# Start-up of the macaron kernel: weight ternarisation through ScalarE Sign, reordered first layernorms and down projection, first softplus through the decay banks, early up-projections

A Trainium2 kernel in raw Bass, reviewed for correctness before it was run.

## The reference

~~~python
import numpy as np
import jax
import jax.numpy as jnp
def _softmax(x, axis=-1):
    return jax.nn.softmax(x, axis=axis)
def _gelu(x):
    return jax.nn.gelu(x, approximate=True)
def _silu(x):
    return jax.nn.silu(x)
def _sigmoid(x):
    return jax.nn.sigmoid(x)
def _layernorm(x, axis=-1, eps=1e-05):
    m = jnp.mean(x, axis=axis, keepdims=True)
    v = jnp.var(x, axis=axis, keepdims=True)
    return (x - m) / jnp.sqrt(v + eps)
def _scatter_add(tgt, idx, src, axis=0):
    return tgt.at[idx].add(src)
def _segment_sum(src, seg, n):
    return jax.ops.segment_sum(src, seg, n)
kernel_name = 'mk_macaron_d1_jaxref_r4_6ff480'
def setup_inputs(seed: int=0):
    np.random.seed(seed)
    _w = jnp.asarray
    def _L0_attn_setup():
        import jax, jax.numpy as jnp
        import numpy as np
        B, L, D_INNER, D_STATE, DT_RANK = (4, 256, 512, 16, 128)
        key = jax.random.key(seed)
        ks = jax.random.split(key, 4)
        x = jax.random.normal(ks[0], (B, L, D_INNER), dtype=jnp.float32)
        W_x = jax.random.normal(ks[1], (DT_RANK + 2 * D_STATE, D_INNER), dtype=jnp.float32) * 0.02
        W_dt = jax.random.uniform(ks[2], (D_INNER, DT_RANK), dtype=jnp.float32, minval=-0.1, maxval=0.1)
        b_dt = jax.random.normal(ks[3], (D_INNER,), dtype=jnp.float32) * 0.02
        A_log = jnp.log(jnp.tile(jnp.arange(1, D_STATE + 1, dtype=jnp.float32)[None, :], (D_INNER, 1)))
        D_param = jnp.ones((D_INNER,), dtype=jnp.float32)
        return {'x': x, 'W_x': W_x, 'W_dt': W_dt, 'b_dt': b_dt, 'A_log': A_log, 'D_param': D_param}
    _L0_attn_in = _L0_attn_setup()
    def _L0_ffn_setup():
        import jax, jax.numpy as jnp
        import numpy as np
        EPS = 1e-08
        def _quantize(w):
            gamma = jnp.mean(jnp.abs(w))
            return jnp.clip(jnp.round(w / (gamma + EPS)), -1.0, 1.0)
        def _bitlinear(x, w):
            return jnp.matmul(x, _quantize(w).T)
        key = jax.random.key(seed)
        k1, k2, k3, k4 = jax.random.split(key, 4)
        d, h = (512, 1408)
        x = jax.random.normal(k1, (4, 512, d), dtype=jnp.float32)
        w1 = jax.random.normal(k2, (h, d), dtype=jnp.float32)
        w2 = jax.random.normal(k3, (h, d), dtype=jnp.float32)
        w3 = jax.random.normal(k4, (d, h), dtype=jnp.float32)
        return {'x': x, 'w1': w1, 'w2': w2, 'w3': w3}
    _L0_ffn_in = _L0_ffn_setup()
    _d = {'L0_attn_x': _L0_attn_in['x'], 'L0_attn_W_x': _L0_attn_in['W_x'], 'L0_attn_W_dt': _L0_attn_in['W_dt'], 'L0_attn_b_dt': _L0_attn_in['b_dt'], 'L0_attn_A_log': _L0_attn_in['A_log'], 'L0_attn_D_param': _L0_attn_in['D_param'], 'L0_ffn_w1': _L0_ffn_in['w1'], 'L0_ffn_w2': _L0_ffn_in['w2'], 'L0_ffn_w3': _L0_ffn_in['w3']}
    _x0 = _d['L0_attn_x']
    _d['L0_attn_x'] = jax.random.normal(jax.random.fold_in(jax.random.key(seed), 1), (1, 2048, 512), dtype=_x0.dtype)
    del _x0
    return _d
def reference(L0_attn_x, L0_attn_W_x, L0_attn_W_dt, L0_attn_b_dt, L0_attn_A_log, L0_attn_D_param, L0_ffn_w1, L0_ffn_w2, L0_ffn_w3):
    def _L0_attn_ref(x, W_x, W_dt, b_dt, A_log, D_param):
        import jax, jax.numpy as jnp
        import numpy as np
        B, L, D_INNER, D_STATE, DT_RANK = (4, 256, 512, 16, 128)
        Bn, Ln, Din = x.shape
        xz = jnp.einsum('bld,kd->blk', x, W_x)
        dt_raw = xz[..., :DT_RANK]
        b_ssm = xz[..., DT_RANK:DT_RANK + D_STATE]
        c_ssm = xz[..., DT_RANK + D_STATE:]
        dt = jax.nn.softplus(jnp.einsum('blr,dr->bld', dt_raw, W_dt) + b_dt)
        a = -jnp.exp(A_log)
        d_a = jnp.exp(dt[..., None] * a[None, None])
        dbx = dt[..., None] * b_ssm[:, :, None, :] * x[..., None]
        def step(h, inp):
            da_t, dbx_t, c_t = inp
            h = da_t * h + dbx_t
            y = jnp.einsum('bdn,bn->bd', h, c_t)
            return (h, y)
        h0 = jnp.zeros((Bn, Din, D_STATE), dtype=x.dtype)
        _, ys = jax.lax.scan(step, h0, (jnp.swapaxes(d_a, 0, 1), jnp.swapaxes(dbx, 0, 1), jnp.swapaxes(c_ssm, 0, 1)))
        y = jnp.swapaxes(ys, 0, 1)
        return y + x * D_param
    def _L0_ffn_ref(x, w1, w2, w3):
        import jax, jax.numpy as jnp
        import numpy as np
        EPS = 1e-08
        def _quantize(w):
            gamma = jnp.mean(jnp.abs(w))
            return jnp.clip(jnp.round(w / (gamma + EPS)), -1.0, 1.0)
        def _bitlinear(x, w):
            return jnp.matmul(x, _quantize(w).T)
        x1 = _bitlinear(x, w1)
        x2 = _bitlinear(x, w2)
        hidden = jax.nn.sigmoid(x1) * x2
        return _bitlinear(hidden, w3)
    x = L0_attn_x
    x = x + 0.5 * _L0_ffn_ref(_layernorm(x, axis=-1), L0_ffn_w1, L0_ffn_w2, L0_ffn_w3)
    x = x + _L0_attn_ref(_layernorm(x, axis=-1), L0_attn_W_x, L0_attn_W_dt, L0_attn_b_dt, L0_attn_A_log, L0_attn_D_param)
    x = x + 0.5 * _L0_ffn_ref(_layernorm(x, axis=-1), L0_ffn_w1, L0_ffn_w2, L0_ffn_w3)
    return x
_drawn_inputs = setup_inputs
def setup_inputs(seed=0):
    import zlib
    import numpy as np
    out = dict(_drawn_inputs(seed))
    spreads = {'L0_attn_D_param': (1.0, 0.6)}
    factors = {'L0_attn_W_x': 8.0, 'L0_attn_W_dt': 8.0, 'L0_attn_b_dt': 34.483, 'L0_attn_A_log': 8.0}
    for name, (base, spread) in spreads.items():
        noise = np.random.default_rng([zlib.crc32(name.encode()), seed]).standard_normal(out[name].shape)
        drawn = base * np.exp(spread * noise) if base else spread * noise
        out[name] = jnp.asarray(drawn.astype(out[name].dtype))
    for name, factor in factors.items():
        out[name] = (out[name] * factor).astype(out[name].dtype)
    return out
~~~

## The kernel before

This version passed the check below.

Parts that the change does not touch are left out, as marked.

~~~python
from contextlib import ExitStack
import concourse.bass as bass
from concourse import mybir
F32 = mybir.dt.float32
F16 = mybir.dt.float16
ALU = mybir.AluOpType
ACT = mybir.ActivationFunctionType
P = 128
T, D, H = 2048, 512, 1408
NS, RANK = 16, 128
KD, KH = D // P, H // P
TC = 256
DBX_RING, PROD_RING, X_RING = 3, 3, 3
ROWS = 4
HID_RING = 8
NC = T // TC
BC = 2 * NS
LN_EPS, Q_EPS = 1e-5, 1e-8
X_SCALE = 32.0
HID_SCALE = 2 * X_SCALE
AT_PE = dict(
    up1=[0, 1, 1, 1, 2, 3, 20, 22, 30, 30, 31], down1=[50, 53],
    up2=[53, 60, 70, 70, 70, 71, 72, 80, 92, 112, 123], down2=[151, 153], mean2=30, var2=33, spread2=53,
    mean1=70, var1=71, spread1=73, xz=81, z0=91, z1=93, mean0=131, var0=131, spread0=143)
AT_ACT = dict(
# ... lines 26 to 29 left out
AT_DVE = dict(
# ... lines 31 to 33 left out
AT_POOL = dict(
# ... lines 35 to 38 left out
def macaron(nc, xT, w_xT, w_dtT, b_dt, a_log, d_param, w1T, w2T, w3T, outT):
    ctx = ExitStack()
    with ctx:
        ctx.enter_context(nc.allow_non_contiguous_dma(reason="small per-channel parameters"))
        def sb(name, shape, dt=F32):
            return ctx.enter_context(nc.sbuf_tensor(name, shape, dt))
        def pb(name, shape):
            return ctx.enter_context(nc.psum_tensor(name, shape, F32))
        def sem(name):
            return ctx.enter_context(nc.semaphore(name))
# ... lines 49 to 91 left out
        x_lo = sb("x_lo", [P, 2, KD, TC], F16)
        tanh = sb("tanh", [P, 3, TC])
        hid = sb("hid", [P, HID_RING, TC])
        hid_hi = sb("hid_hi", [P, KH, TC], F16)
        hid_lo = sb("hid_lo", [P, KH, TC], F16)
        dt_raw = sb("dt_raw", [P, TC])
        bc_out = sb("bc_out", [BC, TC])
        bc_dram = nc.dram_tensor("bc_dram", (2, BC, TC), F32, kind="Internal").ap()
        sp_e = sb("sp_e", [P, KD, TC])
        sp_t = sb("sp_t", [P, KD, TC])
        decay = [pb(f"decay{i}", [P, 2, TC]) for i in range(2)]
        states = pb("states", [P, KD, TC])
        work = [pb(f"work{i}", [P, 2, TC]) for i in range(3)]
        stat = pb("stat", [P, 2, TC])
        gamma_bank = decay[0]
        ln0_bank, z1_bank, bc_bank = work[1], work[0], work[2]
        w_loaded = [[sem(f"w{m}_{q}_loaded") for q in range(KD)] for m in range(3)]
        params_loaded = sem("params_loaded")
        x_loaded = [sem("x_even_loaded"), sem("x_odd_loaded")]
        x2_stored = [sem(f"x2_{i}_stored") for i in range(X_RING)]
        consts_ready = sem("consts_ready")
        ident_zeroed, ident_ready = sem("ident_zeroed"), sem("ident_ready")
        abs_summed_act, abs_summed_dve = sem("abs_summed_act"), sem("abs_summed_dve")
        gamma_summed, thr_step = sem("gamma_summed"), sem("thr_step")
        below_ready, quantised = sem("below_ready"), sem("quantised")
        below_pool = sem("below_ready_pool")
        a_exp, a_ready = sem("a_exp"), sem("a_ready")
        ln_mean = [sem(f"ln{i}_mean") for i in range(3)]
        ln_centred = [sem(f"ln{i}_centred") for i in range(3)]
        ln_square = [sem(f"ln{i}_square") for i in range(3)]
        ln_var = [sem(f"ln{i}_var") for i in range(3)]
        ln_std = [sem(f"ln{i}_std") for i in range(3)]
        ln_rstd = [sem(f"ln{i}_rstd") for i in range(3)]
        ln_spread = [sem(f"ln{i}_spread") for i in range(3)]
        ln_out = [sem(f"ln{i}_out") for i in range(3)]
        ln_hi = [sem("ffn1_in_hi"), None, sem("ffn2_in_hi")]
        ln_lo = [sem("ffn1_in_lo"), None, sem("ffn2_in_lo")]
        fold_x = [sem(f"ln{i}_fold_x") for i in range(3)]
        fold_sq = [sem(f"ln{i}_fold_sq") for i in range(3)]
        up_done, tanh_done, hid_done = sem("up_done"), sem("tanh_done"), sem("hid_done")
        hi_done, lo_done = sem("hid_hi_done"), sem("hid_lo_done")
# ... lines 133 to 154 left out
        EVENS, ODDS = NS // 2, NS // 2 - 1
# ... lines 156 to 160 left out
            return (NS - 1) * c + (n if n == 0 else n - 1)
        def prod_user(use):
            c, i = divmod(use, NS - 1)
            return c, (i if i == 0 else i + 1)
        def wait_x1_added(engine, c):
            if first(c):
                engine.wait_ge(first_x1_added, 1)
            else:
                engine.wait_ge(x1_added, 16 * c)
        def which_before(f, which):
            return which if isinstance(f, int) and f in (1, 2 * NC - 1) else 1 - which
        def hid_slot(which, h):
            return (h + which * HID_RING // 2) % HID_RING
        W1_CUT = 5
        W_CUTS = [0, 2, 5, 8, KH]
        W_DVE = [(0, 1), (0, 3)]
        DVE_QUARTERS = [sum(w <= m for w, _ in W_DVE) for m in range(3)]
        ACT_QUARTERS = [KD * (m + 1) - DVE_QUARTERS[m] for m in range(3)]
        def first(c):
            return isinstance(c, int) and c == 0
        def last(c):
            return isinstance(c, int) and c == NC - 1
        def before_last(c):
            return isinstance(c, int) and c == NC - 2
        def scan_all(engine, scan_chunk):
            for c in range(NC):
                scan_chunk(c, c % 2)
        def bcast(row):
            return row.unsqueeze(1).to_broadcast([P, KD, TC])
        def softplus_tail(waits, engine, c, par):
            waits.wait_ge(sp_w, c + 1)
            engine.tensor_tensor(sp_t[:, :, :], sp_e[:, :, :], sp_t[:, :, :], ALU.subtract).then_inc(sp_tail, 1)
            waits.wait_ge(sp_tail, 3 * c + 1)
            waits.wait_ge(sp_ln, c + 1)
            engine.tensor_tensor(sp_t[:, :, :], sp_l, sp_t[:, :, :], ALU.add).then_inc(sp_tail, 1)
            waits.wait_ge(sp_tail, 3 * c + 2)
            engine.tensor_tensor(dt[:, par, :, :], dt[:, par, :, :], sp_t[:, :, :], ALU.add).then_inc(sp_tail, 1)
            waits.wait_ge(sp_tail, 3 * c + 3)
            engine.tensor_tensor(u[:, par, :, :], dt[:, par, :, :], xln[:, :, :], ALU.mult).then_inc(u_done, 1)
        def fold(waits, engine, summed, count, dst, src):
            engine.tensor_tensor(dst[:, 0:2, :], src[:, 0:2, :], src[:, 2:4, :], ALU.add).then_inc(summed, 1)
            waits.wait_ge(summed, 2 * count - 1)
            engine.tensor_tensor(dst[:, 0, :], dst[:, 0, :], dst[:, 1, :], ALU.add).then_inc(summed, 1)
        def weights(m, lo, hi):
            if m < 2:
                return ((q1, q2)[m][:, :, lo * P:hi * P],
# ... lines 207 to 210 left out
        def _(sp):
# ... lines 212 to 215 left out
            def load_x(par, tok):
                nc.sync.dma_start(x_in[:, par, :, :], x_v[:, :, tok]).then_inc(x_loaded[par], 16)
            def load_w(m):
                n_tiles = KD if m < 2 else KH
# ... lines 220 to 229 left out
            load_w(2)
            nc.sync.dma_start(wx[:, :, :], wx_v[:, :, 0:RANK]).then_inc(params_loaded, 16)
            nc.sync.dma_start(wbc[:, :, :], wx_v[:, :, RANK:RANK + BC]).then_inc(params_loaded, 16)
            nc.sync.dma_start(wdt[:, :], w_dtT).then_inc(params_loaded, 16)
            nc.sync.dma_start(a_neg[:, :, :], a_log.rearrange("(k p) n -> p k n", p=P)).then_inc(params_loaded, 16)
            nc.sync.dma_start(bdt[:, :], b_dt.rearrange("(k p) -> p k", p=P)).then_inc(params_loaded, 16)
            nc.sync.dma_start(dpar[:, :], d_param.rearrange("(k p) -> p k", p=P)).then_inc(params_loaded, 16)
            def tokens(c):
                return slice(c * TC, (c + 1) * TC) if isinstance(c, int) else bass.ds(c * TC, TC)
# ... lines 239 to 285 left out
        def _(pe):
# ... lines 287 to 310 left out
            def ffn_up(f, which, h):
# ... lines 312 to 327 left out
                ins.then_inc(up_done, 1)
            def ffn_down(f, which, pair):
                bank = bank_of(which, KH + pair)
                pe.wait_ge(hid_done, KH * f + KH - 2 + pair)
# ... lines 332 to 345 left out
            def project_dt_raw(c):
                pe.wait_ge(ln_out[1], c + 1)
                for k in range(KD):
                    ins = mm(stat[:, 0, :], wx[:, k, :], xln[:, k, :], k == 0, k == KD - 1)
                ins.then_inc(dt_raw_mm, 1)
            def project_bc(c, bank):
                for k in range(KD):
                    ins = mm(bank[0:BC, 1, :], wbc[:, k, :], xln[:, k, :], k == 0, k == KD - 1)
                ins.then_inc(bc_mm, 1)
            def project_dt(c, pair, bank):
                pe.wait_ge(dt_raw_done, c + 1)
                if not first(c):
                    pe.wait_ge(bc_read, c + 1)
                    if pair == 1:
                        pe.wait_ge(z_read, KD * c + 2)
                for j in range(2):
                    m = 2 * pair + j
                    ins = mm(bank[:, j, :], wdt[:, m * P:(m + 1) * P], dt_raw[:, :], True, True)
                ins.then_inc(z_done, 1)
            def gamma_of(m):
                pe.wait_ge(abs_summed_act, ACT_QUARTERS[m])
                pe.wait_ge(abs_summed_dve, DVE_QUARTERS[m])
                if m:
                    pe.wait_ge(thr_step, 3 * m - 2)
                for q in range(KD):
                    ins = mm(gamma_bank[:, 0, m:m + 1], ones[:, :], part_sum[:, m, q:q + 1], q == 0, q == KD - 1)
                ins.then_inc(gamma_summed, 1)
            pe.wait_ge(consts_ready, 3)
            pe.wait_ge(x_loaded[0], 16)
            ln_mean_of(0, 1, x_in[:, 0, :, :])
            ln_var_of(0, 1)
            gamma_of(0)
            pe.wait_ge(ident_ready, 1)
            ln_spread_of(0, 1)
            gamma_of(1)
            pe.wait_ge(ln_hi[0], 1)
            pe.wait_ge(ln_lo[0], 1)
            for h in range(KH):
                if h in W_CUTS:
                    pe.wait_ge(quantised, 3 + W_CUTS.index(h))
                if h == 2:
                    gamma_of(2)
                ffn_up(0, 0, h)
            pe.wait_ge(quantised, 10)
            for pair in range(2):
                ffn_down(0, 0, pair)
            pe.wait_ge(hid_done, KH)
            ln_mean_of(0, 2, None, ln0_bank)
            pe.wait_ge(ln_out[0], 1)
            ln_mean_of(1, 1, None)
            ln_var_of(1, 1, True)
            ln_spread_of(1, 1)
            pe.wait_ge(params_loaded, 16 * 6)
            project_dt_raw(0)
            ln_var_of(0, 2, True, ln0_bank)
            project_dt(0, 0, stat)
            project_dt(0, 1, z1_bank)
            ln_spread_of(0, 2, ln0_bank)
            project_bc(0, bc_bank)
            pe.wait_ge(z_read, KD)
            def beside_scan(c, now):
                if not first(c):
                    if now == AT_PE["mean2"]:
                        if last(c):
                            pe.wait_ge(z_read, KD * NC)
                        else:
                            pe.wait_ge(ln_out[0], c + 2)
                        ln_mean_of(2, c, None)
                    if now == AT_PE["var2"]:
                        ln_var_of(2, c, True)
                    if now == AT_PE["spread2"]:
                        ln_spread_of(2, c)
                if not last(c):
                    if now == AT_PE["mean1"]:
                        pe.wait_ge(down_read, 2 * ffn1_pass(c + 1) + 2)
                        if first(c):
                            pe.wait_ge(z_read, KD)
                        else:
                            pe.wait_ge(ln_out[2], c)
# ... lines 425 to 431 left out
                        project_bc(c + 1, stat)
                    if now == AT_PE["z0"]:
                        project_dt(c + 1, 0, stat)
                    if now == AT_PE["z1"]:
                        project_dt(c + 1, 1, stat)
                if not last(c) and not before_last(c):
                    if now == AT_PE["mean0"]:
                        pe.wait_ge(z_read, KD * (c + 2))
                        ln_mean_of(0, c + 3, None)
                    if now == AT_PE["var0"]:
                        ln_var_of(0, c + 3)
                    if now == AT_PE["spread0"]:
                        ln_spread_of(0, c + 3)
                if not last(c):
                    for h in due(AT_PE["up1"], now):
                        if h == 0:
                            pe.wait_ge(ln_hi[0], c + 2)
                            pe.wait_ge(ln_lo[0], c + 2)
                        ffn_up(ffn1_pass(c + 1), 0, h)
                    for pair in due(AT_PE["down1"], now):
                        ffn_down(ffn1_pass(c + 1), 0, pair)
                if not first(c):
                    for h in due(AT_PE["up2"], now):
                        if h == 0:
                            pe.wait_ge(ln_hi[2], c)
                            pe.wait_ge(ln_lo[2], c)
                        ffn_up(ffn2_pass(c - 1), 1, h)
                    for pair in due(AT_PE["down2"], now):
                        ffn_down(ffn2_pass(c - 1), 1, pair)
            def scan_chunk(c, par):
                for s in range(NS):
# ... lines 463 to 467 left out
            ln_spread_of(2, NC)
            pe.wait_ge(ln_hi[2], NC)
            pe.wait_ge(ln_lo[2], NC)
            for h in range(KH):
                ffn_up(ffn2_pass(NC - 1), 1, h)
# ... lines 473 to 475 left out
        def _(act):
            def ln_square_of(i, count):
                act.wait_ge(ln_centred[i], count)
                nc.scalar.activation(square[i][:, :, :], centred[i][:, :, :], ACT.Square).then_inc(ln_square[i], 1)
            def ln_std_of(i, count, bank=stat):
                act.wait_ge(ln_var[i], count)
                s = 1.0 if i == 1 else 1.0 / X_SCALE
                e = 0 if i == 1 else 1
                nc.scalar.activation(std[i][:, :], bank[:, 1, 0:TC // P], ACT.Sqrt, scale=s * s,
                                     bias=zero_eps[:, e:e + 1]).then_inc(ln_std[i], 1)
            def ln_hi_of(i, count, f):
                act.wait_ge(ln_out[i], count)
                if f is not None:
                    act.wait_ge(up_done, KH * f + KH)
                which = 0 if i == 0 else 1
                nc.scalar.activation(x_hi[:, which, :, :], centred[i][:, :, :], ACT.Copy).then_inc(ln_hi[i], 1)
            def gate(f, which, h):
                if not (isinstance(f, int) and KH * f + h < 3):
                    act.wait_ge(hid_done, KH * f + h - (2 if h > 2 else 0))
                act.wait_ge(up_done, KH * f + h + 1)
                nc.scalar.activation(tanh[:, h % 3, :], bank_of(which, h)[:, 0, :], ACT.Tanh,
                                     scale=0.5 / X_SCALE).then_inc(tanh_done, 1)
            def hidden_hi(f, which, h):
                unit = KH * f + h
                act.wait_ge(hid_done, unit + 1)
                if h == 0 and not (isinstance(f, int) and f == 0):
                    act.wait_ge(down_done, 2 * f)
                nc.scalar.activation(hid_hi[:, h, :], hid[:, hid_slot(which, h), :], ACT.Copy).then_inc(hi_done, 1)
            def read_dt_raw(c):
                act.wait_ge(dt_raw_mm, c + 1)
                if not first(c):
                    act.wait_ge(bc_mm, c + 1)
                nc.scalar.activation(dt_raw[:, :], stat[:, 0, :], ACT.Copy).then_inc(dt_raw_done, 1)
            def read_bc(c, bank=stat):
                act.wait_ge(bc_mm, c + 1)
                if not first(c):
                    act.wait_ge(bc_stored, 16 * c)
                nc.scalar.activation(bc_out[:, :], bank[0:BC, 1, :], ACT.Copy).then_inc(bc_read, 1)
            def d_times_xln(c):
                act.wait_ge(ln_out[1], c + 1)
                if c >= X_RING:
                    act.wait_ge(x2_stored[c % X_RING], 16 * (c // X_RING))
                for m in range(KD):
                    ins = nc.scalar.activation(x2[:, c % X_RING, m, :], xln[:, m, :], ACT.Copy, scale=dpar[:, m:m + 1])
                ins.then_inc(d_xln_done, 1)
            def read_z(c, m, par, bank=stat):
                act.wait_ge(z_done, 2 * c + m // 2 + 1)
                nc.scalar.activation(sp_e[:, m, :], bank[:, m % 2, :], ACT.Abs, bias=bdt[:, m:m + 1])
                nc.scalar.activation(dt[:, par, m, :], bank[:, m % 2, :], ACT.Relu,
                                     bias=bdt[:, m:m + 1]).then_inc(z_read, 1)
            def softplus_logs(c):
                act.wait_ge(z_read, KD * (c + 1))
                nc.scalar.activation(sp_e[:, :, :], sp_e[:, :, :], ACT.Exp, scale=-1.0).then_inc(sp_exp, 1)
                act.wait_ge(sp_exp, c + 1)
                if not first(c):
                    nc.scalar.activation(sp_t[:, :, :], sp_e[:, :, :], ACT.Identity, bias=ones[:, 0:1]).then_inc(sp_plus1, 1)
                    act.wait_ge(sp_plus1, c)
                    nc.scalar.activation(sp_t[:, :, :], sp_t[:, :, :], ACT.Identity, bias=minus_one[:, 0:1]).then_inc(sp_w, 1)
                nc.scalar.activation(sp_l, sp_e[:, :, :], ACT.Ln, bias=ones[:, 0:1]).then_inc(sp_ln, 1)
            def decays(c, n, par, pair):
                g = NS * c + n
                if n == 0 and pair == 0:
                    act.wait_ge(sp_tail, 3 * (c + 1))
                if not (isinstance(g, int) and g == 0):
                    act.wait_ge(scan_done, KD * (g - 1) + 2 * pair + 2)
                for j in range(2):
                    k = 2 * pair + j
# ... lines 543 to 550 left out
            def sum_abs(m, q):
                n_tiles = KD if m < 2 else KH
                width = H if m < 2 else D
                lo, hi = n_tiles * q // KD * width, n_tiles * (q + 1) // KD * width
                act.wait_ge(w_loaded[m][q], 16)
                dump = (q1, q2, q3)[m][:, :, :].rearrange("p a b -> p (a b)")
                nc.scalar.activation(dump[:, lo:hi], w_raw[m][:, lo:hi], ACT.Abs,
                                     accum_out=part_sum[:, m, q:q + 1]).then_inc(abs_summed_act, 1)
            act.wait_ge(consts_ready, 3)
            ln_square_of(0, 1)
            sum_abs(0, 0)
            sum_abs(0, 2)
            ln_std_of(0, 1)
            for q in range(KD):
                sum_abs(1, q)
            ln_hi_of(0, 1, None)
            for q in range(KD):
                sum_abs(2, q)
            for h in range(KH):
                gate(0, 0, h)
                if h:
                    hidden_hi(0, 0, h - 1)
            hidden_hi(0, 0, KH - 1)
            ln_square_of(1, 1)
            ln_std_of(1, 1)
            ln_square_of(0, 2)
            read_dt_raw(0)
            ln_std_of(0, 2, ln0_bank)
            act.wait_ge(params_loaded, 16 * 6)
            nc.scalar.activation(a_neg[:, :, :], a_neg[:, :, :], ACT.Exp).then_inc(a_exp, 1)
            act.wait_ge(a_exp, 1)
            nc.scalar.activation(a_neg[:, :, :], a_neg[:, :, :], ACT.Copy, scale=-1.0).then_inc(a_ready, 1)
            act.wait_ge(a_ready, 1)
            for m in range(KD):
                read_z(0, m, 0, stat if m < 2 else z1_bank)
            read_bc(0, bc_bank)
            softplus_logs(0)
            ln_hi_of(0, 2, 0)
            decays(0, 0, 0, 0)
            decays(0, 0, 0, 1)
            def beside_scan(c, par, now):
                if not first(c):
                    if now == AT_ACT["std2"]:
                        ln_std_of(2, c)
                    if now == AT_ACT["square2"]:
                        ln_square_of(2, c)
                    if now == AT_ACT["x_hi2"]:
                        ln_hi_of(2, c, None if isinstance(c, int) and c == 1 else ffn2_pass(c - 2))
                if not last(c):
                    if now == AT_ACT["std1"]:
                        ln_std_of(1, c + 2)
                    if now == AT_ACT["square1"]:
                        ln_square_of(1, c + 2)
# ... lines 604 to 650 left out
        def _(dve):
# ... lines 652 to 669 left out
            def residual(f, which, pair, dst, src):
                dve.wait_ge(down_done, 2 * f + pair + 1)
                two = slice(2 * pair, 2 * pair + 2)
                nc.vector.scalar_tensor_tensor(out=dst[:, two, :], in0=bank_of(which, KH + pair)[:, :, :], scalar=0.5 / HID_SCALE,
                                               in1=src[:, two, :], op0=ALU.mult, op1=ALU.add).then_inc(down_read, 1)
            def make_first_x1d():
                dve.wait_ge(ln_out[1], 1)
                dve.wait_ge(params_loaded, 16 * 6)
                for m in range(KD):
                    ins = nc.vector.scalar_tensor_tensor(out=x2[:, 0, m, :], in0=xln[:, m, :], scalar=dpar[:, m:m + 1],
                                                         in1=x1[:, m, :], op0=ALU.mult, op1=ALU.add)
                ins.then_inc(first_x1_added, 1)
            def first_softplus_w():
                dve.wait_ge(sp_exp, 1)
                nc.vector.tensor_scalar(sp_t[:, :, :], sp_e[:, :, :], 1.0, -1.0, ALU.add, ALU.add).then_inc(sp_w, 1)
            def scans(c, n, pair):
                g = NS * c + n
# ... lines 687 to 692 left out
                for k in range(2 * pair, 2 * pair + 2):
                    state = 0.0 if first(c) else last_state[:, n, k:k + 1]
                    nc.vector.tensor_tensor_scan(out=states[:, k, :], data0=decay[pair][:, k % 2, :],
                                                 data1=dbx[:, g % DBX_RING, k, :], initial=state,
                                                 op0=ALU.mult, op1=ALU.add).then_inc(scan_done, 1)
            def prod_of(c, n):
                return y[:, 0, :, :] if n == 1 else prod[:, prod_use(c, n) % PROD_RING, :, :]
# ... lines 700 to 721 left out
            nc.vector.memset(zero_eps[:, 0:1], LN_EPS)
            nc.vector.memset(zero_eps[:, 1:2], LN_EPS / (X_SCALE * X_SCALE)).then_inc(consts_ready, 1)
            def threshold(m):
                dve.wait_ge(gamma_summed, m + 1)
                nc.vector.tensor_scalar(gam[:, m:m + 1], gamma_bank[:, 0, m:m + 1], 1.0 / (D * H), Q_EPS, ALU.mult, ALU.add).then_inc(thr_step, 1)
                dve.wait_ge(thr_step, 3 * m + 1)
                nc.vector.tensor_scalar(thr[:, m, 0:1], gam[:, m:m + 1], 0.5, None, ALU.mult).then_inc(thr_step, 1)
                nc.vector.tensor_scalar(thr[:, m, 1:2], gam[:, m:m + 1], -0.5, None, ALU.mult).then_inc(thr_step, 1)
                dve.wait_ge(thr_step, 3 * m + 3)
            centre(0, 1, x_in[:, 0, :, :])
            for m, q in W_DVE:
                dve.wait_ge(w_loaded[m][q], 16)
                nc.vector.tensor_reduce(part_sum[:, m, q:q + 1], w_raw[m][:, q * H:(q + 1) * H], mybir.AxisListType.X, ALU.add,
                                        apply_absolute_value=True).then_inc(abs_summed_dve, 1)
            invert_std(0, 1)
            def quantise(m, piece, lo, hi):
                q, w = weights(m, lo, hi)
                if piece < 8:
                    nc.vector.tensor_scalar(q, w, thr[:, m, 1:2], None, ALU.is_lt).then_inc(below_ready, 1)
                    dve.wait_ge(below_ready, piece + 1)
                else:
                    dve.wait_ge(below_pool, piece - 7)
                nc.vector.scalar_tensor_tensor(out=q, in0=w, scalar=thr[:, m, 0:1], in1=q,
                                               op0=ALU.is_gt, op1=ALU.subtract).then_inc(quantised, 1)
            threshold(0)
            quantise(0, 0, 0, W1_CUT)
            normalise(0, 1, centred[0])
            quantise(0, 1, W1_CUT, KH)
            threshold(1)
            quantise(1, 2, W_CUTS[0], W_CUTS[1])
            quantise(1, 3, W_CUTS[1], W_CUTS[2])
            hidden(0, 0, 0)
            quantise(1, 4, W_CUTS[2], W_CUTS[3])
            threshold(2)
            hidden(0, 0, 1)
            quantise(1, 5, W_CUTS[3], W_CUTS[4])
            hidden(0, 0, 2)
            hidden(0, 0, 3)
            for i in range(4):
                quantise(2, 6 + i, W_CUTS[i], W_CUTS[i + 1])
                for h in range(4 + 2 * i, min(6 + 2 * i, KH)):
                    hidden(0, 0, h)
            for pair in range(2):
                residual(0, 0, pair, x1, x_in[:, 0, :, :])
            dve.wait_ge(down_read, 2)
            fold(dve, nc.vector, fold_x[1], 1, square[1], x1)
            centre(1, 1, x1[:, :, :])
            dve.wait_ge(ln_square[1], 1)
            fold(dve, nc.vector, fold_sq[1], 1, square[1], square[1])
            dve.wait_ge(ln_hi[0], 1)
            dve.wait_ge(ln_lo[0], 1)
            centre(0, 2, x_in[:, 1, :, :], ln0_bank)
            invert_std(1, 1)
            normalise(1, 1, xln)
            make_first_x1d()
            invert_std(0, 2)
            normalise(0, 2, centred[0], ln0_bank)
            first_softplus_w()
            softplus_tail(dve, nc.vector, 0, 0)
            def beside_scan(c, par, now):
                if not first(c):
                    if now == AT_DVE["centre2"]:
                        centre(2, c, x2[:, (c - 1) % X_RING, :, :])
                    if now == AT_DVE["recip2"]:
                        invert_std(2, c)
                    if now == AT_DVE["norm2"]:
                        normalise(2, c, centred[2])
                    for pair in due(AT_DVE["res2"], now):
                        residual(ffn2_pass(c - 1), 1, pair, x2[:, (c - 1) % X_RING, :, :], x2[:, (c - 1) % X_RING, :, :])
                if not last(c):
                    for pair in due(AT_DVE["res1"], now):
                        if pair == 0:
                            wait_x1_added(dve, c)
                        residual(ffn1_pass(c + 1), 0, pair, x1, x_in[:, 1 - par, :, :])
# ... lines 796 to 830 left out
            dve.wait_ge(odd_added, 16 * odds_before(NC - 1, NS - 1))
            nc.vector.tensor_tensor(x2_out, x2_out, y[:, 0, :, :], ALU.add).then_inc(last_sum, 1)
            times_c(NC - 1, NS - 1)
            dve.wait_ge(last_sum, 1)
            nc.vector.tensor_tensor(x2_out, x2_out, prod_of(NC - 1, NS - 2), ALU.add).then_inc(last_sum, 1)
            dve.wait_ge(last_sum, 2)
            dve.wait_ge(prod_done, NS * NC)
            nc.vector.tensor_tensor(x2_out, x2_out, prod_of(NC - 1, NS - 1), ALU.add).then_inc(last_sum, 1)
            dve.wait_ge(last_sum, 3)
            fold(dve, nc.vector, fold_x[2], NC, square[2], x2_out)
            centre(2, NC, x2_out)
            dve.wait_ge(ln_square[2], NC)
            fold(dve, nc.vector, fold_sq[2], NC, square[2], square[2])
            invert_std(2, NC)
            normalise(2, NC, centred[2])
            dve.wait_ge(ln_hi[2], NC)
            nc.vector.tensor_tensor(x_lo[:, 1, :, :], centred[2][:, :, :], x_hi[:, 1, :, :], ALU.subtract).then_inc(ln_lo[2], 1)
            for h in range(KH):
                hidden(ffn2_pass(NC - 1), 1, h)
# ... lines 850 to 852 left out
        def _(pool):
            def ln_lo_of(i, count, f):
                pool.wait_ge(ln_hi[i], count)
                which = 0 if i == 0 else 1
                nc.gpsimd.tensor_tensor(x_lo[:, which, :, :], centred[i][:, :, :], x_hi[:, which, :, :],
                                        ALU.subtract).then_inc(ln_lo[i], 1)
            def hidden_lo(f, which, h):
                unit = KH * f + h
                pool.wait_ge(hi_done, unit + 1)
                nc.gpsimd.tensor_tensor(hid_lo[:, h, :], hid[:, hid_slot(which, h), :], hid_hi[:, h, :], ALU.subtract).then_inc(lo_done, 1)
            def fold_squares(i, count):
                pool.wait_ge(ln_square[i], count)
                fold(pool, nc.gpsimd, fold_sq[i], count, square[i], square[i])
            def times_b(c, n, par):
                g = NS * c + n
                group = g // ROWS
                if n == 0:
                    pool.wait_ge(u_done, c + 1)
                pool.wait_ge(b_loaded[group % 2], 16 * (group // 2 + 1))
                if g >= DBX_RING:
                    pool.wait_ge(scan_done, KD * (g - DBX_RING + 1))
                nc.gpsimd.tensor_tensor(dbx[:, g % DBX_RING, :, :], u[:, par, :, :], bcast(b_row[:, group % 2, n % ROWS, :]),
                                        ALU.mult).then_inc(dbx_done, 1)
            def add_prod(c, n):
                prod_n = prod[:, prod_use(c, n) % PROD_RING, :, :]
                if n % 2 == 0:
                    wait_x1_added(pool, c)
                    if n > 0:
                        pool.wait_ge(even_added, 16 * evens_before(c, n))
                    pool.wait_ge(prod_done, NS * c + n + 1)
                    nc.gpsimd.dma_start(x2[:, c % X_RING, :, :], prod_n, accum_op=ALU.add).then_inc(even_added, 16)
                elif n > 1:
                    if n > 3:
                        pool.wait_ge(odd_added, 16 * odds_before(c, n))
                    pool.wait_ge(prod_done, NS * c + n + 1)
                    nc.gpsimd.dma_start(y[:, 0, :, :], prod_n, accum_op=ALU.add).then_inc(odd_added, 16)
            def add_odds(c):
                pool.wait_ge(even_added, 16 * EVENS * (c + 1))
                pool.wait_ge(odd_added, 16 * ODDS * (c + 1))
                nc.gpsimd.dma_start(x2[:, c % X_RING, :, :], y[:, 0, :, :], accum_op=ALU.add).then_inc(y_added, 16)
            def add_x1(c):
                pool.wait_ge(d_xln_done, c)
                nc.gpsimd.dma_start(x2[:, c % X_RING, :, :], x1[:, :, :], accum_op=ALU.add).then_inc(x1_added, 16)
            nc.gpsimd.memset(ident[:, :], 0.0).then_inc(ident_zeroed, 1)
            pool.wait_ge(ident_zeroed, 1)
            nc.gpsimd.affine_select(out=ident[:, :], in_=ident[:, :], compare_op=ALU.not_equal, fill=1.0,
                                    base=0, pattern=[[-1, P]], channel_multiplier=1).then_inc(ident_ready, 1)
            pool.sem_inc(fold_x[0], 2)
            pool.sem_inc(fold_sq[0], 2)
            ln_lo_of(0, 1, None)
            for h in range(2):
                hidden_lo(0, 0, h)
            pool.wait_ge(thr_step, 9)
            for i in range(2):
                q, w = weights(2, W_CUTS[2 + i], W_CUTS[3 + i])
                nc.gpsimd.tensor_scalar(q, w, thr[:, 2, 1:2], None, ALU.is_lt).then_inc(below_pool, 1)
                for h in range(2 * i + 2, 2 * i + 4):
                    hidden_lo(0, 0, h)
            for h in range(6, KH):
                hidden_lo(0, 0, h)
            pool.wait_ge(ln_var[0], 1)
            pool.wait_ge(x_loaded[1], 16)
            fold(pool, nc.gpsimd, fold_x[0], 2, square[0], x_in[:, 1, :, :])
            fold_squares(0, 2)
            ln_lo_of(0, 2, 0)
            def beside_scan(c, par, now):
                if not first(c):
                    if now == AT_POOL["add_odds"]:
                        add_odds(c - 1)
                    if now == AT_POOL["fold_x2"]:
                        pool.wait_ge(y_added, 16 * c)
                        fold(pool, nc.gpsimd, fold_x[2], c, square[2], x2[:, (c - 1) % X_RING, :, :])
                    if now == AT_POOL["fold_sq2"]:
                        fold_squares(2, c)
                    if now == AT_POOL["x_lo2"]:
                        ln_lo_of(2, c, None)
                if not last(c) and now == AT_POOL["add_x1"]:
                    add_x1(c + 1)
                if not last(c) and now == AT_POOL["softplus"]:
                    softplus_tail(pool, nc.gpsimd, c + 1, 1 - par)
                if not last(c) and not before_last(c):
                    if now == AT_POOL["fold_x0"]:
                        pool.wait_ge(x_loaded[par], 8 * (c + 2 - par) + 16)
                        fold(pool, nc.gpsimd, fold_x[0], c + 3, square[0], x_in[:, par, :, :])
                    if now == AT_POOL["x_lo0"]:
# ... lines 938 to 962 left out
def kernel(L0_attn_x, L0_attn_W_x, L0_attn_W_dt, L0_attn_b_dt, L0_attn_A_log, L0_attn_D_param,
# ... lines 964 to 981 left out
    args = [nc.dram_tensor(name, a.shape, mybir.dt.from_np(a.dtype), kind="ExternalInput").ap()
            for name, a in arrays.items()]
    out = nc.dram_tensor("outT", (D, T), F32, kind="ExternalOutput").ap()
# ... lines 985 to 988 left out
~~~

## The change

The change shortens the serial start before the first scan chunk. Part of the ternary quantisation moves to ScalarE: `Sign(w + thr)` followed by one VectorE `is_gt`/`min` replaces two VectorE passes or a GpSimd pass. The second token tile's layernorm is interleaved with the first down projection, and the first SSM layernorm reads `x1` directly instead of a folded copy. The first `z` goes to the still idle decay banks, with Abs on ScalarE and Relu on VectorE, so the work banks are free for three up-projections of the next tile before the scan starts.

~~~diff
--- before.py
+++ after.py
@@ -103,9 +103,9 @@
         states = pb("states", [P, KD, TC])
         work = [pb(f"work{i}", [P, 2, TC]) for i in range(3)]
         stat = pb("stat", [P, 2, TC])
         gamma_bank = decay[0]
-        ln0_bank, z1_bank, bc_bank = work[1], work[0], work[2]
+        ln0_bank = work[1]
         w_loaded = [[sem(f"w{m}_{q}_loaded") for q in range(KD)] for m in range(3)]
         params_loaded = sem("params_loaded")
         x_loaded = [sem("x_even_loaded"), sem("x_odd_loaded")]
         x2_stored = [sem(f"x2_{i}_stored") for i in range(X_RING)]
@@ -113,9 +113,9 @@
         ident_zeroed, ident_ready = sem("ident_zeroed"), sem("ident_ready")
         abs_summed_act, abs_summed_dve = sem("abs_summed_act"), sem("abs_summed_dve")
         gamma_summed, thr_step = sem("gamma_summed"), sem("thr_step")
         below_ready, quantised = sem("below_ready"), sem("quantised")
-        below_pool = sem("below_ready_pool")
+        sign_ready, first_relu = sem("sign_ready"), sem("first_relu")
         a_exp, a_ready = sem("a_exp"), sem("a_ready")
         ln_mean = [sem(f"ln{i}_mean") for i in range(3)]
         ln_centred = [sem(f"ln{i}_centred") for i in range(3)]
         ln_square = [sem(f"ln{i}_square") for i in range(3)]
@@ -172,8 +172,11 @@
         def hid_slot(which, h):
             return (h + which * HID_RING // 2) % HID_RING
         W1_CUT = 5
         W_CUTS = [0, 2, 5, 8, KH]
+        W2_READY = [2, 4, 5, 6]
+        BY_SIGN = 2
+        UP_EARLY = 3
         W_DVE = [(0, 1), (0, 3)]
         DVE_QUARTERS = [sum(w <= m for w, _ in W_DVE) for m in range(3)]
         ACT_QUARTERS = [KD * (m + 1) - DVE_QUARTERS[m] for m in range(3)]
         def first(c):
@@ -381,29 +384,34 @@
             pe.wait_ge(ln_hi[0], 1)
             pe.wait_ge(ln_lo[0], 1)
             for h in range(KH):
                 if h in W_CUTS:
-                    pe.wait_ge(quantised, 3 + W_CUTS.index(h))
+                    pe.wait_ge(quantised, W2_READY[W_CUTS.index(h)])
                 if h == 2:
                     gamma_of(2)
                 ffn_up(0, 0, h)
-            pe.wait_ge(quantised, 10)
-            for pair in range(2):
-                ffn_down(0, 0, pair)
             pe.wait_ge(hid_done, KH)
             ln_mean_of(0, 2, None, ln0_bank)
+            pe.wait_ge(quantised, 10)
+            ffn_down(0, 0, 0)
+            ln_var_of(0, 2, True, ln0_bank)
+            ffn_down(0, 0, 1)
+            ln_spread_of(0, 2, ln0_bank)
             pe.wait_ge(ln_out[0], 1)
-            ln_mean_of(1, 1, None)
-            ln_var_of(1, 1, True)
+            pe.wait_ge(down_read, 2)
+            ln_mean_of(1, 1, x1)
+            ln_var_of(1, 1)
             ln_spread_of(1, 1)
+            pe.wait_ge(ln_hi[0], 2)
+            pe.wait_ge(ln_lo[0], 2)
+            ffn_up(1, 0, 0)
             pe.wait_ge(params_loaded, 16 * 6)
             project_dt_raw(0)
-            ln_var_of(0, 2, True, ln0_bank)
-            project_dt(0, 0, stat)
-            project_dt(0, 1, z1_bank)
-            ln_spread_of(0, 2, ln0_bank)
-            project_bc(0, bc_bank)
-            pe.wait_ge(z_read, KD)
+            project_dt(0, 0, decay[0])
+            project_dt(0, 1, decay[1])
+            project_bc(0, stat)
+            for h in range(1, UP_EARLY):
+                ffn_up(1, 0, h)
             def beside_scan(c, now):
                 if not first(c):
                     if now == AT_PE["mean2"]:
                         if last(c):
@@ -443,8 +451,10 @@
                     if now == AT_PE["spread0"]:
                         ln_spread_of(0, c + 3)
                 if not last(c):
                     for h in due(AT_PE["up1"], now):
+                        if first(c) and h < UP_EARLY:
+                            continue
                         if h == 0:
                             pe.wait_ge(ln_hi[0], c + 2)
                             pe.wait_ge(ln_lo[0], c + 2)
                         ffn_up(ffn1_pass(c + 1), 0, h)
@@ -565,28 +575,41 @@
                 sum_abs(1, q)
             ln_hi_of(0, 1, None)
             for q in range(KD):
                 sum_abs(2, q)
+            def sign(m, lo, hi, n):
+                act.wait_ge(thr_step, 3 * m + 3)
+                act.wait_ge(abs_summed_act, ACT_QUARTERS[m])
+                q, w = weights(m, lo, hi)
+                nc.scalar.activation(q, w, ACT.Sign, bias=thr[:, m, 0:1]).then_inc(sign_ready, 1)
+            for i in range(BY_SIGN, 4):
+                sign(1, W_CUTS[i], W_CUTS[i + 1], i)
             for h in range(KH):
                 gate(0, 0, h)
                 if h:
                     hidden_hi(0, 0, h - 1)
+                if 1 <= h <= 4:
+                    sign(2, W_CUTS[h - 1], W_CUTS[h], h)
+                if h == 6:
+                    act.wait_ge(params_loaded, 16 * 6)
+                    nc.scalar.activation(a_neg[:, :, :], a_neg[:, :, :], ACT.Exp).then_inc(a_exp, 1)
+                    act.wait_ge(a_exp, 1)
+                    nc.scalar.activation(a_neg[:, :, :], a_neg[:, :, :], ACT.Copy, scale=-1.0).then_inc(a_ready, 1)
             hidden_hi(0, 0, KH - 1)
+            ln_square_of(0, 2)
+            ln_std_of(0, 2, ln0_bank)
+            ln_hi_of(0, 2, 0)
             ln_square_of(1, 1)
             ln_std_of(1, 1)
-            ln_square_of(0, 2)
-            read_dt_raw(0)
-            ln_std_of(0, 2, ln0_bank)
-            act.wait_ge(params_loaded, 16 * 6)
-            nc.scalar.activation(a_neg[:, :, :], a_neg[:, :, :], ACT.Exp).then_inc(a_exp, 1)
-            act.wait_ge(a_exp, 1)
-            nc.scalar.activation(a_neg[:, :, :], a_neg[:, :, :], ACT.Copy, scale=-1.0).then_inc(a_ready, 1)
+            act.wait_ge(dt_raw_mm, 1)
+            nc.scalar.activation(dt_raw[:, :], stat[:, 0, :], ACT.Copy).then_inc(dt_raw_done, 1)
+            for m in range(KD):
+                act.wait_ge(z_done, m // 2 + 1)
+                nc.scalar.activation(sp_e[:, m, :], decay[m // 2][:, m % 2, :], ACT.Abs, bias=bdt[:, m:m + 1]).then_inc(z_read, 1)
+            softplus_logs(0)
+            read_bc(0)
             act.wait_ge(a_ready, 1)
-            for m in range(KD):
-                read_z(0, m, 0, stat if m < 2 else z1_bank)
-            read_bc(0, bc_bank)
-            softplus_logs(0)
-            ln_hi_of(0, 2, 0)
+            act.wait_ge(first_relu, KD)
             decays(0, 0, 0, 0)
             decays(0, 0, 0, 1)
             def beside_scan(c, par, now):
                 if not first(c):
@@ -733,51 +756,57 @@
                 dve.wait_ge(w_loaded[m][q], 16)
                 nc.vector.tensor_reduce(part_sum[:, m, q:q + 1], w_raw[m][:, q * H:(q + 1) * H], mybir.AxisListType.X, ALU.add,
                                         apply_absolute_value=True).then_inc(abs_summed_dve, 1)
             invert_std(0, 1)
-            def quantise(m, piece, lo, hi):
+            def quantise(m, nth, lo, hi):
                 q, w = weights(m, lo, hi)
-                if piece < 8:
-                    nc.vector.tensor_scalar(q, w, thr[:, m, 1:2], None, ALU.is_lt).then_inc(below_ready, 1)
-                    dve.wait_ge(below_ready, piece + 1)
-                else:
-                    dve.wait_ge(below_pool, piece - 7)
+                nc.vector.tensor_scalar(q, w, thr[:, m, 1:2], None, ALU.is_lt).then_inc(below_ready, 1)
+                dve.wait_ge(below_ready, nth)
                 nc.vector.scalar_tensor_tensor(out=q, in0=w, scalar=thr[:, m, 0:1], in1=q,
                                                op0=ALU.is_gt, op1=ALU.subtract).then_inc(quantised, 1)
+            def quantise_signed(m, nth, lo, hi):
+                q, w = weights(m, lo, hi)
+                dve.wait_ge(sign_ready, nth)
+                nc.vector.scalar_tensor_tensor(out=q, in0=w, scalar=thr[:, m, 0:1], in1=q,
+                                               op0=ALU.is_gt, op1=ALU.min).then_inc(quantised, 1)
+            def first_relu_of(m):
+                dve.wait_ge(z_read, 2 * (m // 2) + 2)
+                nc.vector.tensor_scalar(dt[:, 0, m, :], decay[m // 2][:, m % 2, :], bdt[:, m:m + 1], 0.0,
+                                        ALU.add, ALU.max).then_inc(first_relu, 1)
             threshold(0)
-            quantise(0, 0, 0, W1_CUT)
+            quantise(0, 1, 0, W1_CUT)
             normalise(0, 1, centred[0])
-            quantise(0, 1, W1_CUT, KH)
             threshold(1)
             quantise(1, 2, W_CUTS[0], W_CUTS[1])
-            quantise(1, 3, W_CUTS[1], W_CUTS[2])
+            quantise(0, 3, W1_CUT, KH)
+            quantise(1, 4, W_CUTS[1], W_CUTS[2])
             hidden(0, 0, 0)
-            quantise(1, 4, W_CUTS[2], W_CUTS[3])
+            quantise_signed(1, 1, W_CUTS[2], W_CUTS[3])
             threshold(2)
             hidden(0, 0, 1)
-            quantise(1, 5, W_CUTS[3], W_CUTS[4])
+            quantise_signed(1, 2, W_CUTS[3], W_CUTS[4])
             hidden(0, 0, 2)
             hidden(0, 0, 3)
             for i in range(4):
-                quantise(2, 6 + i, W_CUTS[i], W_CUTS[i + 1])
+                quantise_signed(2, 3 + i, W_CUTS[i], W_CUTS[i + 1])
                 for h in range(4 + 2 * i, min(6 + 2 * i, KH)):
                     hidden(0, 0, h)
-            for pair in range(2):
-                residual(0, 0, pair, x1, x_in[:, 0, :, :])
-            dve.wait_ge(down_read, 2)
-            fold(dve, nc.vector, fold_x[1], 1, square[1], x1)
-            centre(1, 1, x1[:, :, :])
-            dve.wait_ge(ln_square[1], 1)
-            fold(dve, nc.vector, fold_sq[1], 1, square[1], square[1])
             dve.wait_ge(ln_hi[0], 1)
             dve.wait_ge(ln_lo[0], 1)
             centre(0, 2, x_in[:, 1, :, :], ln0_bank)
+            residual(0, 0, 0, x1, x_in[:, 0, :, :])
+            invert_std(0, 2)
+            residual(0, 0, 1, x1, x_in[:, 0, :, :])
+            normalise(0, 2, centred[0], ln0_bank)
+            centre(1, 1, x1[:, :, :])
             invert_std(1, 1)
             normalise(1, 1, xln)
             make_first_x1d()
-            invert_std(0, 2)
-            normalise(0, 2, centred[0], ln0_bank)
+            dve.wait_ge(params_loaded, 16 * 6)
+            for m in range(KD):
+                first_relu_of(m)
             first_softplus_w()
+            dve.wait_ge(first_relu, KD)
             softplus_tail(dve, nc.vector, 0, 0)
             def beside_scan(c, par, now):
                 if not first(c):
                     if now == AT_DVE["centre2"]:
@@ -899,21 +928,14 @@
                                     base=0, pattern=[[-1, P]], channel_multiplier=1).then_inc(ident_ready, 1)
             pool.sem_inc(fold_x[0], 2)
             pool.sem_inc(fold_sq[0], 2)
             ln_lo_of(0, 1, None)
-            for h in range(2):
+            for h in range(KH):
                 hidden_lo(0, 0, h)
-            pool.wait_ge(thr_step, 9)
-            for i in range(2):
-                q, w = weights(2, W_CUTS[2 + i], W_CUTS[3 + i])
-                nc.gpsimd.tensor_scalar(q, w, thr[:, 2, 1:2], None, ALU.is_lt).then_inc(below_pool, 1)
-                for h in range(2 * i + 2, 2 * i + 4):
-                    hidden_lo(0, 0, h)
-            for h in range(6, KH):
-                hidden_lo(0, 0, h)
-            pool.wait_ge(ln_var[0], 1)
-            pool.wait_ge(x_loaded[1], 16)
-            fold(pool, nc.gpsimd, fold_x[0], 2, square[0], x_in[:, 1, :, :])
+                if h == 6:
+                    pool.wait_ge(ln_var[0], 1)
+                    pool.wait_ge(x_loaded[1], 16)
+                    fold(pool, nc.gpsimd, fold_x[0], 2, square[0], x_in[:, 1, :, :])
             fold_squares(0, 2)
             ln_lo_of(0, 2, 0)
             def beside_scan(c, par, now):
                 if not first(c):
~~~

## The check

The check is the build for the chip, then a run in the instruction-level simulator with its race detector on. The run must end, and the outputs must be finite and agree with the reference within bounds. The ways it can end:

A. it passes
B. a data race: two accesses to the same memory (SBUF, PSUM or DRAM) that nothing orders, a PSUM bank conflict among them
C. a semaphore race: a wait that different increments can meet, or an increment or clear that is not ordered with a wait and can change what the wait sees
D. deadlock or hang: instructions wait on each other for ever, whether the build finds the cycle, the simulator stops, or the run times out
E. NaN or inf turns up in an output or on the way
F. wrong values: finite, but they differ from the reference by more than the check allows
G. a read of memory that was never written or still holds another tile's data, or an access out of bounds
H. the build refuses the kernel: no space, an operand or instruction that the hardware rules do not allow, or a check of the builder such as low-precision accumulation
I. the chip stops the program with an error

## The review, before the run

**Quantisation.** `min((w > thr), Sign(w + thr))` gives 1 above the threshold, 0 between and at both edges, and -1 below. This matches round-half-even followed by clip. The Sign overwrites the abs-sum dump in `q`. It waits `thr_step >= 3*m+3` and `abs_summed_act >= ACT_QUARTERS[m]`, with `ACT_QUARTERS` = [2, 6, 10].

**Counts.**
- `below_ready`: `nth` runs 1, 2, 3, 4 in program order.
- `sign_ready`: two W2 pieces, then four W3 pieces. The waits are 1, 2, then 3 to 6.
- `quantised`: W1[0:5]=1, W2[0:2]=2, W1[5:]=3, W2[2:5]=4, W2[5:8]=5, W2[8:]=6, W3=7..10. `W2_READY = [2, 4, 5, 6]` at h=0, 2, 5, 8 covers both matrices, and h=5 needs W1[5:], which is already covered at h=2.

**Deadlock in the first FFN.** The third Sign (ACT, h=1) needs `threshold(2)`. That needs `gamma_of(2)` (PE, h=2), which needs `quantised >= 4`, reached before `hidden(0, 0, 0)`. VectorE runs `threshold(2)` before `hidden(0, 0, 1)`, so nothing circles. Each later W3 Sign precedes the gate that VectorE needs next. GpSimd's fold after h=6 waits only on `ln_var[0]` and a load.

**Interleaved layernorm.**
- PE runs mean0, down 0, var0, down 1, spread0. VectorE runs centre0, residual 0, invert, residual 1, normalise. Each wait between the two, some of them through ScalarE or GpSimd, is met by an earlier item on the other engine.
- `fold_x[0]` reaches 4: 2 by `sem_inc`, 2 by the fold.
- `ln_mean_of(0, 2, None, ln0_bank)` follows `hid_done >= KH`. The down-projection waits (`KH - 2 + pair`) fit work[h % 3], so the pairs use work[2] and work[0], apart from work[1].
- The explicit `dve.wait_ge(down_read, 2)` is gone, but PE waits `down_read, 2` before `ln_mean_of(1, 1, x1)`. `centre(1, 1, ...)` is ordered through `ln_mean`.

**Early up-projections.** work[0] and work[2] are free by `down_read >= 2`. work[1] is free because `ln_hi[0] >= 2` implies `normalise(0, 2, ...)` finished reading it. `x_hi`/`x_lo` have their waits. The scan skips exactly h < 3 in chunk 0, so `up_done` keeps its total.

**First z.** `decay[0]` last held gamma; PE's `quantised >= 10` follows that read. By the Trainium skill's PSUM page, two engines may not touch one bank and quadrant at once, even both reading. `first_relu_of` waits `z_read >= 2*(m//2)+2`, so both ScalarE Abs reads of that bank have ended. `act.wait_ge(first_relu, KD)` precedes the decay writes, and VectorE waits `first_relu` before the softplus tail. `z_read` still rises by 4.

**stat.**
- `project_bc(0, stat)` follows `project_dt`, which waited `dt_raw_done`, so ScalarE's dt_raw read is over.
- The next writer is mean1 in chunk 0. Its `z_read >= KD` does not cover `read_bc(0)`. However, `down_read >= 4` depends on gates of pass 1, which ScalarE issues after `read_bc(0)`. The bank is ordered.

**Raw weights.** `w_raw` may share storage with loop buffers. The last Sign reads precede the last `quantised` increments. New writes to `x1`, `square[1]`, `sp_e` and `dt` all come after PE's `quantised >= 10`.

**Least trust.** The first folds on `fold_x[1]` and `fold_sq[1]` were removed with no `sem_inc` to replace them. If the unseen scan code calls `ln_mean_of(1, c + 2, None)`, PE would wait for ever, two counts short. The visible `pe.wait_ge(down_read, 2 * ffn1_pass(c + 1) + 2)` just before that call is needed for a direct read of `x1`. No fold for layernorm 1 appears in GpSimd's visible steps. That closes it as far as the shown lines allow.

Build: no new SBUF or PSUM, one semaphore more. The removed names `z1_bank`, `bc_bank` and `below_pool` have no remaining visible use.

Chances: A 77%, B 8%, C 2%, D 6%, E 1%, F 3%, G 1%, H 2%, I 0%.
Forecast: A

## The result

The version passed the check.

## An earlier try

An earlier version of this change failed with a data race:

~~~text
PsumBankConflict: PSUM bank conflict (core 0): Activation READ(decay0) and the earlier DVE READ(decay0) both use PSUM bank 0, partitions 0-31, and nothing orders them: the earlier instruction is DVE instruction #58 and engine Activation is only synchronized with DVE instructions through #52. Two engines may not access one 2048-byte PSUM bank within the same 32-partition quadrant at the same time, reads included and whether or not their bytes overlap (here partitions 0-127 on DVE and 0-127 on Activation): the bank is one single-ported RAM per partition and the hardware does not arbitrate. On trn2 the NEFF runs to completion and NRT reports TRAINIUM_NC_ERROR_TYPE_PSUM_COLLISION (NRT_EXEC_COMPLETED_WITH_ERR, code 1004), a colliding read can return corrupted data and a colliding Activation or DVE write is mostly dropped; measured for every pairing of a PE write, an Activation read or write and a DVE read or write in one block, clean across quadrants and across banks. Order the two with a semaphore wait, or put them on different banks. (neuron-cc's scheduler fences such pairs, in a pass concourse does not run; Tile serializes the accesses to each PSUM bank.)
[cut]
~~~

From that version to this one:

~~~diff
--- before.py
+++ after.py
@@ -763,19 +763,19 @@
                 dve.wait_ge(below_ready, nth)
                 nc.vector.scalar_tensor_tensor(out=q, in0=w, scalar=thr[:, m, 0:1], in1=q,
                                                op0=ALU.is_gt, op1=ALU.subtract).then_inc(quantised, 1)
             def quantise_signed(m, nth, lo, hi):
                 q, w = weights(m, lo, hi)
                 dve.wait_ge(sign_ready, nth)
                 nc.vector.scalar_tensor_tensor(out=q, in0=w, scalar=thr[:, m, 0:1], in1=q,
                                                op0=ALU.is_gt, op1=ALU.min).then_inc(quantised, 1)
             def first_relu_of(m):
-                dve.wait_ge(z_done, m // 2 + 1)
+                dve.wait_ge(z_read, 2 * (m // 2) + 2)
                 nc.vector.tensor_scalar(dt[:, 0, m, :], decay[m // 2][:, m % 2, :], bdt[:, m:m + 1], 0.0,
                                         ALU.add, ALU.max).then_inc(first_relu, 1)
             threshold(0)
             quantise(0, 1, 0, W1_CUT)
             normalise(0, 1, centred[0])
             threshold(1)
             quantise(1, 2, W_CUTS[0], W_CUTS[1])
             quantise(0, 3, W1_CUT, KH)
             quantise(1, 4, W_CUTS[1], W_CUTS[2])
~~~

## Why

**First softplus.** Two engines read the same z. `project_dt(0, 0, decay[0])` and `project_dt(0, 1, decay[1])` put two channel blocks in each bank. ScalarE takes Abs of all four blocks, and VectorE takes add/max of the same four. A `[P, 2, TC]` F32 tile is 2 × 256 × 4 = 2048 bytes, one PSUM bank, so both blocks of a pair share it.

The earlier try waited on `z_done, m // 2 + 1`. That orders VectorE after the matmul only, and the run stopped with "Activation READ(decay0) and the earlier DVE READ(decay0)". The only line that differs in the version that passed is `dve.wait_ge(z_read, 2 * (m // 2) + 2)`.

Each Abs increments `z_read` once. Blocks 0 and 1 wait for 2, and blocks 2 and 3 wait for 4, so both Abs reads of a bank have ended before VectorE opens it. A wait of `m + 1` would let block 0 start while Abs of block 1 still reads `decay[0]`. That would leave the same kind of conflict (not run).

**The decay banks before and after.** `gamma_bank = decay[0]` is last read in `threshold(2)`. PE passes `quantised >= 10` after that and before it writes z. Afterwards `act.wait_ge(first_relu, KD)` stands before `decays(0, 0, 0, 0)`. That call also waits `sp_tail >= 3`, which VectorE reaches only after its own `dve.wait_ge(first_relu, KD)`. The decay writes therefore look ordered twice.

**Ternary values.** The new form is `min(w > thr, Sign(w + thr))`. Above `thr` it gives min(1, 1) = 1. Between the edges it gives min(0, 1) = 0. At `w = thr` it gives min(0, 1) = 0, and at `w = -thr` min(0, 0) = 0. Below it gives -1. The old pair of comparisons gives the same five values. Had the old `ALU.subtract` been kept with Sign, the middle range would have become -1 (not run).

**Counts.** VectorE now increments `quantised` in the order W1[0:5], W2[0:2], W1[5:], W2[2:5], W2[5:8], W2[8:], then W3. `W2_READY = [2, 4, 5, 6]` matches this order. The old expression `3 + W_CUTS.index(h)` would give 3, 4, 5, 6. That is also sufficient, but the first up-projection would wait one piece longer.

**No cycle at the third threshold.** ScalarE's first W3 Sign waits `thr_step >= 9`. `threshold(2)` on VectorE stands before `hidden(0, 0, 1)` and needs `gamma_of(2)`. PE issues that at `h == 2` after `quantised >= 4`, which VectorE reaches before `hidden(0, 0, 0)`.

**stat.** PE no longer waits for z after `project_bc(0, stat)`. The chunk-0 `mean1` step has `z_read >= KD`, which is reached before `read_bc(0)`. It also has `down_read >= 2 * ffn1_pass(c + 1) + 2`. The second wait needs the gates of pass 1, which ScalarE runs after `read_bc(0)`.

**Early up-projections.** `if first(c) and h < UP_EARLY: continue` skips exactly the three issued before the scan. The `ln_hi[0]` and `ln_lo[0]` waits were copied in front of the first of them. Without the skip `up_done` would run three ahead (not run).

**Not settled.** `bank_of` and the `ln_mean_of` and `ln_var_of` bodies are left out. That work[0] to work[2] are free rests on the visible waits plus a mapping read from context. The removed first folds on `fold_x[1]` and `fold_sq[1]` starve no wait, since the run ended. No timing is shown, so whether the start is shorter is unknown.

## On a chip

The simulator pass does not show what the chip's Sign table returns when `w + thr` is very close to zero. The Trainium skill's page "ScalarE: Activation LUTs" gives sign the tightest generation budget and a single-rounding affine, but no chip run of this kernel is shown. Whether the reordering saves time is also open, and nothing shown speaks to it.

## The review in hindsight

The forecast was right. The step that decided it is the "First z" paragraph. It applied the rule that reads against reads of one bank collide, and tied `z_read >= 2*(m//2)+2` to both Abs reads of the pair. The earlier try failed exactly there.

Two weaknesses remain. The review gave its least trust to the missing fold increments, though the two-engine read of one PSUM bank was the tighter place. It closed that place correctly all the same.

It also took the work-bank mapping "work[h % 3]" from the way the down-projection waits fit it, while `bank_of` is left out. What it then drew from the mapping should have been marked as an inference. The closing of `stat` through the pass-1 gates was a sound step, because the visible `z_read` wait alone does not cover `read_bc(0)`.

## What to carry to other kernels

When work on one PSUM bank and quadrant is split between ScalarE and VectorE, waiting for the matmul is not enough. Two reads of one bank and quadrant also need an order between them. Count the wait per bank, not per slice: it must cover every access the other engine makes to that bank before handing it over, and that engine's later accesses need a wait in the other direction. When a separate bank is given up and a shared one reused, find the wait that covers the last reader, since an older count may be reached before that read.
